# Pairwise feature interaction and top MLP of a recommendation model

A Trainium2 kernel in raw Bass, and a series of changes to it. Each change is traced through the code, then its result is given.

The kernel takes 2048 samples in eight chunks of 256, forms the 351 pairwise dot products of 27 feature rows per sample, and feeds them with the dense vector through four MLP layers and an output row. The tensor engine transposes weights and rows, computes Gram blocks into the four-bank `gram_ps` ring and layer products into `acc` and `side_ps`; each layer product is the sum of three float32r products of high and low parts. The scalar engine drains PSUM with bias and ReLU, and the vector and Pool engines split values into high and low parts and order the pair columns of `w0`. In the first chunk the vector engine moves each Gram block from `gram_ps` to `grams`; it is then spilled to DRAM and gathered back as pair rows. Every order between engines rests on counted semaphores, and some staging tensors share SBUF addresses with tensors written later, such as `w_raw` with `w_lo` and the `w0` staging area with `h_a`.

## The inputs

The reference program's inputs, by name, type and shape:

~~~text
r_bottom_output: float32 [2048, 27, 128]
r_bottom_mlp_output: float32 [2048, 128]
L0_rec_w0: float32 [1024, 480]
L0_rec_b0: float32 [1024]
L0_rec_w1: float32 [1024, 1024]
L0_rec_b1: float32 [1024]
L0_rec_w2: float32 [512, 1024]
L0_rec_b2: float32 [512]
L0_rec_w3: float32 [256, 512]
L0_rec_b3: float32 [256]
L0_rec_w_out: float32 [1, 256]
L0_rec_b_out: float32 [1]
~~~

## The kernel

This version passes the check below.

~~~python
from contextlib import ExitStack
import concourse.bass as bass
from concourse import mybir
F32 = mybir.dt.float32
F32R = mybir.dt.float32r
ALU = mybir.AluOpType
ACT = mybir.ActivationFunctionType
BATCH, FEATS, DIM = 2048, 27, 128
PAIRS = FEATS * (FEATS - 1) // 2
LAYERS = [(DIM + PAIRS + 1, 1024), (1024, 1024), (1024, 512), (512, 256)]
P = 128
CHUNK = 256
CHUNKS = BATCH // CHUNK
GROUP = 4
RUN = CHUNK // GROUP
GROUP_ROWS = GROUP * FEATS
QUAD = 32
UNIT_GROUPS = 4
UNIT_COLS = UNIT_GROUPS * GROUP_ROWS
UNITS = RUN // UNIT_GROUPS
ROWS_RING = 8
K_TILES = [-(-k // P) for k, _ in LAYERS]
M_TILES = [m // P for _, m in LAYERS]
TILE0 = [sum(K_TILES[j] * M_TILES[j] for j in range(n)) for n in range(5)]
W0_GROUPS = TILE0[1] // 4
W_GROUPS = TILE0[4] // 4 + 1
W0_ALL, SMALL, W1_ALL = list(range(W0_GROUPS)), [W0_GROUPS], list(range(9, 25))
W2_ALL, W3_ALL = list(range(25, 33)), list(range(33, 35))
ORDER = W0_ALL + SMALL + W1_ALL + W2_ALL + W3_ALL
BEFORE_CHUNK = ORDER.index(W1_ALL[0])
HIGH, LOW, ALL = (0, 1), (2,), (0, 1, 2)
FIRST_SLOT = [sum(M_TILES[:n]) for n in range(4)]
SLOTS = sum(M_TILES)
LAST_LAYER = [(0, 0, 3, HIGH), (1, 0, 3, HIGH), (0, 3, 4, HIGH), (1, 3, 4, HIGH), (0, 0, 4, LOW), (1, 0, 4, LOW)]
ACC_RING, GRAM_RING, TURN_RING, UNIT_BANKS = 3, 4, 4, 2
XT_RING, UNIT_LAG = 4, 1
assert ACC_RING + 1 + GRAM_RING == 8
RING_OF = [n % 3 for n in range(SLOTS - 1)] + [1]
HOOK, FIRST_HOOK, UNITS_A_HOOK = 36, 6, 2
W1_HOOK, FIRST_UNIT = 2, 6
AHEAD, AHEAD_HOOK = 2, 48
AHEAD_UNITS = AHEAD * UNITS_A_HOOK
FULL_ROWS = 112
EARLY_SLOTS = 8
OUT_HOOK, EARLY_TILES = 1, 4
def groups_for(layer, m):
    first = ORDER.index([W0_ALL, W1_ALL, W2_ALL, W3_ALL][layer][0])
    return first + (m + 1) * K_TILES[layer] // 4
def slot_before(slot, first):
    def bank(of):
        return ACC_RING if first and of == ACC_RING else RING_OF[of % SLOTS]
    for of in range(slot - 1, -1 if first else slot - 1 - SLOTS, -1):
        if bank(of) == bank(slot):
            return of
    return None
def slot_of(layer, m):
    return FIRST_SLOT[layer] + m
PIECES = [(0, 9, 14, 0), (9, 4, 14, P), (13, 5, 13, P + 56), (18, 8, 13, 2 * P)]
PIECES_OF = [sum(q // P == t for _, _, _, q in PIECES) for t in range(3)]
BAND = [(q + i * nk, nk) for f, nf, nk, q in PIECES for i in range(nf)]
PAD_ROW, TILE_ROWS = 2 * P + 8 * 13, [9 * 14, 4 * 14 + 5 * 13, 8 * 13 + 1]
assert sum(nk for _, nk in BAND) == PAIRS and len(BAND) == FEATS - 1
def band_of_rows():
    out = []
    for a in range(1, FEATS):
        place = []
        for b in range(a):
            flat = min(x for x in (b * FEATS + a, a * FEATS + b) if 1 <= x % (FEATS + 1) <= BAND[x // (FEATS + 1)][1])
            place.append(BAND[flat // (FEATS + 1)][0] + flat % (FEATS + 1) - 1)
        b = 0
        while b < a:
            n = 1
            while b + n < a and place[b + n] - place[b + n - 1] == (place[b + 1] - place[b]) > 0:
                n += 1
            out.append((a * (a - 1) // 2 + b, n, place[b], place[b + 1] - place[b] if n > 1 else 1))
            b += n
    return out
ROW_RUNS = band_of_rows()
assert len({q + i * d for _, n, q, d in ROW_RUNS for i in range(n)}) == PAIRS
def unit_steps(n, ahead):
    steps = []
    for i in range(UNITS_A_HOOK):
        if n < UNITS // UNITS_A_HOOK:
            steps.append(("raw", ahead, n * UNITS_A_HOOK + i))
    for i in range(UNITS_A_HOOK):
        if n >= UNIT_LAG:
            steps.append(("gram", ahead, (n - UNIT_LAG) * UNITS_A_HOOK + i))
    return steps
UNIT_HOOKS = UNITS // UNITS_A_HOOK + UNIT_LAG
def first_steps():
    steps = []
    for u in range(0, UNITS + 2, 2):
        if u < UNITS:
            steps += [("turn", u), ("turn", u + 1)]
        if u:
            steps += [("early", u - 2), ("early", u - 1)]
    return steps + [("spill",), ("gather",), ("mlp",)] + [("weights", n) for n in range(BEFORE_CHUNK)]
def first_hooks():
    places = [FIRST_UNIT + 5 * i for i in range(UNIT_HOOKS)]
    hooks = [[] for _ in range(3 * sum(K_TILES[n] * M_TILES[n] for n in range(3)) // FIRST_HOOK)]
    for n in range(BEFORE_CHUNK, W_GROUPS):
        hooks[W1_HOOK + 2 * (n - BEFORE_CHUNK)].append(("weights", n))
    for u, place in enumerate(places):
        hooks[place] += unit_steps(u, 1)
    assert places[-1] < AHEAD_HOOK
    for n in range(AHEAD):
        hooks[AHEAD_HOOK + 6 * n] += unit_steps(n, 2)
    return hooks
def hooks_of(now, ahead):
    hooks = [unit_steps(n, 1) for n in range(AHEAD, UNIT_HOOKS)] if now else []
    if ahead:
        hooks += [[] for _ in range(len(hooks), 3 * TILE0[2] // HOOK)] + [unit_steps(n, 2) for n in range(AHEAD)]
    return hooks
def chunk_steps(now, ahead, first):
    steps, done = [], 0
    hooks = first_hooks() if first else hooks_of(now, ahead)
    every = FIRST_HOOK if first else HOOK
    hooks.reverse()
    def products(layer, m, k, k1, parts):
        nonlocal done
        while k < k1:
            n = k1 - k
            n = max(1, min(n, (every - done % every) // len(parts)))
            steps.append(("mm", layer, m, k, k + n, parts))
            k += n
            done += len(parts) * n
            passed = done % every < len(parts) * n
            if passed and hooks:
                steps.extend(hooks.pop())
            if passed and done // every == OUT_HOOK:
                steps.append(("out",))
    if first:
        steps += [("mm", 0, m, 0, 1, ALL) for m in range(EARLY_TILES)]
        steps += [("pairs", 0)]
    for layer in range(3):
        for m in range(M_TILES[layer]):
            if (layer, m) == (2, 2) and now:
                steps.append(("mlp",))
            k = 1 if first and layer == 0 and m < EARLY_TILES else 0
            for parts in (HIGH, LOW) if m == 0 else (ALL,):
                products(layer, m, k, K_TILES[layer], parts)
    assert not any(hooks)
    if now:
        steps.append(("pairs", 1))
    steps += [("mm", 3) + piece for piece in LAST_LAYER]
    return steps
def steps_of(c):
    fixed = isinstance(c, int)
    return chunk_steps(not (fixed and c == CHUNKS - 1), not (fixed and c >= CHUNKS - 2), fixed and c == 0)
def dlrm_program(nc, x, x_mlp, w0, b0, w1, b1, w2, b2, w3, b3, w_out, b_out, y):
    weights = [w0, w1, w2, w3]
    biases = [b0, b1, b2, b3]
    with ExitStack() as ctx:
        def sb(name, shape, dt=F32):
            return ctx.enter_context(nc.sbuf_tensor(name, shape, dt))
        def sem(name):
            return ctx.enter_context(nc.semaphore(name))
        def shared(*specs):
            with ExitStack() as inner:
                return [inner.enter_context(nc.sbuf_tensor(n, s, F32)) for n, s in specs]
        w_hi = sb("w_hi", [P, TILE0[4] * P], F32R)
        w_raw, = shared(("w_raw", [P, TILE0[4] * P]))
        w_lo = sb("w_lo", [P, TILE0[4] * P], F32R)
        x0 = sb("x0", [P, 4, 2, CHUNK], F32R)
        pairs = sb("pairs", [P, 3, CHUNK])
        h_full = sb("h_full", [P, 2, CHUNK])
        stage_w0, = shared(("stage_w0", [P, 8, LAYERS[0][0]]))
        _, weighted = shared(("weighted_gap", [P, 5 * 2 * CHUNK]), ("weighted", [P, CHUNK]))
        h_a = sb("h_a", [P, 8, 2, CHUNK], F32R)
        early_rows, = shared(("early_rows", [P, EARLY_SLOTS, UNIT_GROUPS, DIM]))
        h_b = sb("h_b", [P, 8, 2, CHUNK], F32R)
        rows = sb("rows", [P, ROWS_RING, UNIT_GROUPS, DIM])
        mlp_rows = sb("mlp_rows", [P, 2, P])
        xt = sb("xt", [P, XT_RING, UNIT_GROUPS, GROUP * QUAD])
        grams = sb("grams", [P, FEATS, RUN])
        ident = sb("ident", [P, P])
        stage_small, = shared(("stage_small", [24, P]))
        y_row = sb("y_row", [1, CHUNK])
        small_t = sb("small_t", [P, 24])
        ones = sb("ones", [P, 1], F32R)
        bout = sb("bout", [1, 1])
        acc = ctx.enter_context(nc.psum_tensor("acc", [P, ACC_RING, 512], F32))
        side_ps = ctx.enter_context(nc.psum_tensor("side_ps", [P, 512], F32))
        gram_ps = ctx.enter_context(nc.psum_tensor("gram_ps", [P, GRAM_RING, 512], F32))
        small_loaded = sem("small_loaded")
        w0_loaded = sem("w0_loaded")
        w0_in_order = sem("w0_in_order")
        w1_loaded = [sem(f"w1_loaded{i}") for i in range(4)]
        w2_loaded = [sem(f"w2_loaded{i}") for i in range(2)]
        w3_loaded = sem("w3_loaded")
        early_loaded = [sem(f"early_loaded{i}") for i in range(UNITS)]
        rows_loaded = [sem(f"rows_loaded{i}") for i in range(ROWS_RING)]
        mlp_loaded = sem("mlp_loaded")
        ident_ready = sem("ident_ready")
        pairs_zeroed = sem("pairs_zeroed")
        xt_zeroed = sem("xt_zeroed")
        w_turned = sem("w_turned")
        w_hi_done = sem("w_hi_done")
        w_done = sem("w_done")
        turned = sem("turned")
        xt_done = sem("xt_done")
        gram_done = sem("gram_done")
        grams_done = sem("grams_done")
        spilled = sem("spilled")
        gathered = [sem(f"gathered{t}") for t in range(3)]
        pairs_hi_done = sem("pairs_hi_done")
        pairs_done = sem("pairs_done")
        filled = sem("filled")
        drained = sem("drained")
        high_done = sem("high_done")
        split_done = sem("split_done")
        mlp_turned = sem("mlp_turned")
        mlp_hi_done = sem("mlp_hi_done")
        mlp_done = sem("mlp_done")
        weighed = sem("weighed")
        summed_hi_done = sem("summed_hi_done")
        summed_done = sem("summed_done")
        out_filled = sem("out_filled")
        out_drained = sem("out_drained")
        y_stored = sem("y_stored")
        step_n, step_u, step_c = FEATS * DIM, UNIT_GROUPS * GROUP * FEATS * DIM, CHUNK * FEATS * DIM
        full_dims = [[UNIT_GROUPS * DIM, FULL_ROWS], [DIM, UNIT_GROUPS], [1, DIM]]
        x_full = bass.AP(x.tensor, 0, [[step_c, CHUNKS - 1], [step_u, UNITS]] + full_dims)
        block_dims = [[FEATS * DIM, UNIT_GROUPS * GROUP], [1, QUAD]]
        x_blocks = [bass.AP(x.tensor, QUAD * q, [[step_c, CHUNKS], [step_u, UNITS], [DIM, QUAD]] + block_dims)
                    for q in range(DIM // QUAD)]
        mlp_view = x_mlp.rearrange("(c t p) d -> c p t d", t=2, p=P)
        y_view = y.rearrange("(c n) o -> c o n", n=CHUNK)
        blocks = nc.dram_tensor("blocks", (QUAD, FEATS, CHUNK), F32).ap()
        def split_count(c, slot):
            return c * FIRST_SLOT[3] + slot + 1
        def slot_count(c, slot):
            return c * SLOTS + slot + 1
        def acc_slot(c, slot):
            if isinstance(c, int) and c == 0 and slot == ACC_RING:
                return side_ps[:, 0:CHUNK]
            return acc[:, RING_OF[slot], 0:CHUNK]
        def turned_bank(u):
            return side_ps if u % TURN_RING == ACC_RING else acc[:, u % TURN_RING]
        mlp_bank = side_ps[:, 0:CHUNK]
        out_bank = side_ps[0:1, CHUNK:]
        def in_tile(layer, k, part):
            src = x0 if layer == 0 else h_b if layer == 2 else h_a
            return src[:, k, part, :]
        def weight(part, layer, m, k):
            t = TILE0[layer] + m * K_TILES[layer] + k
            return part[:, t * P:(t + 1) * P]
        def weight_bank(n):
            return gram_ps[:, n % GRAM_RING if n < BEFORE_CHUNK else UNIT_BANKS + n % 2, :]
        def raw_rows(n):
            k = 512 if n == 0 else LAYERS[n][0]
            return w_raw[:, TILE0[n] * P:TILE0[n + 1] * P].rearrange("p (m k) -> p m k", k=k)
        def samples(d, u, j, s):
            if isinstance(d, int) and d == 0:
                at = GROUP_ROWS * j + FEATS * s
                return xt[:, u % XT_RING].rearrange("p j n -> p (j n)")[:, at:at + QUAD]
            return xt[:, u % XT_RING, j, QUAD * s:QUAD * (s + 1)]
        def early_xt(u):
            return xt[:, u % XT_RING].rearrange("p j n -> p (j n)")[:, 0:UNIT_COLS].rearrange("p (q h) -> p q h", h=UNIT_GROUPS)
        def gram_found(d, u):
            bank = u % GRAM_RING if isinstance(d, int) and d == 0 else u % UNIT_BANKS
            return gram_ps[:, bank, 0:P].rearrange("p (j f) -> p j f", f=QUAD)[:, :, 0:FEATS]
        def gram_place(u):
            return grams[:, :, u * UNIT_GROUPS:(u + 1) * UNIT_GROUPS].rearrange("p g j -> p j g")
        def turned_cols(u):
            return turned_bank(u)[:, 0:UNIT_COLS].rearrange("p (h q) -> p q h", h=UNIT_GROUPS)
        def spill_quad(engine, s):
            engine.dma_start(blocks[:, :, s * RUN:(s + 1) * RUN], grams[QUAD * s:QUAD * (s + 1)]).then_inc(spilled, 16)
        def gather_piece(engine, f, nf, nk, q):
            src = bass.AP(blocks.tensor, ((FEATS + 1) * f + 1) * CHUNK, [[(FEATS + 1) * CHUNK, nf], [CHUNK, nk], [1, CHUNK]])
            engine.dma_start(pairs[q % P:q % P + nf * nk, q // P], src).then_inc(gathered[q // P], 16)
        def early_rows_of(u):
            if u < EARLY_SLOTS:
                return early_rows[:, u]
            u -= EARLY_SLOTS
            return rows[:, u]
        def tile_of_group(g):
            return 4 * (g if g < W0_GROUPS else g - 1)
        def cols(ap):
            return ap.rearrange("p (s i) -> p s i", s=GROUP)
        def by_sample(ap):
            return ap.rearrange("p (i s) -> p s i", s=GROUP)
        block = ctx.enter_context(nc.Block())
        @block.sync
        def _(sp):
            def load_early(u):
                sp.dma_start(early_rows_of(u)[0:FULL_ROWS], x_full[0, u]).then_inc(early_loaded[u], 16)
            def load_rows(d, u):
                if isinstance(d, int) and d == 1 and u < ROWS_RING:
                    sp.wait_ge(turned, EARLY_SLOTS + u + 1)
                else:
                    sp.wait_ge(xt_done, d * UNITS + u + 1 - ROWS_RING)
                r = u % ROWS_RING
                for q in range(DIM // QUAD):
                    dst = rows[QUAD * q:QUAD * (q + 1), r].rearrange("p j (a i) -> p (j a) i", i=QUAD)
                    if isinstance(d, int) and d == CHUNKS - 1:
                        n = FEATS if u == UNITS - 1 else QUAD
                        src = bass.AP(x.tensor, d * step_c + u * step_u + QUAD * q, [[DIM, n]] + block_dims)
                        sp.dma_start(dst[0:n], src).then_inc(rows_loaded[r], 16)
                    else:
                        sp.dma_start(dst, x_blocks[q][d, u]).then_inc(rows_loaded[r], 16)
            def load_weights(layer, w, m0, m1, loaded):
                sp.dma_start(raw_rows(layer)[:, m0:m1, :],
                             w.rearrange("(m p) k -> p m k", p=P)[:, m0:m1, :]).then_inc(loaded, 16)
            def spill(d, quads=range(GROUP)):
                sp.wait_ge(grams_done, d * UNITS + UNITS)
                for s in quads:
                    spill_quad(sp, s)
            def gather(d, pieces=PIECES):
                sp.wait_ge(spilled, (d + 1) * GROUP * 16)
                if isinstance(d, int) and d == 0:
                    sp.wait_ge(pairs_zeroed, 1)
                for piece in pieces:
                    gather_piece(sp, *piece)
            def load_mlp(d):
                sp.dma_start(mlp_rows[:, :, :], mlp_view[d]).then_inc(mlp_loaded, 16)
            def store_y(c):
                sp.wait_ge(out_drained, c + 1)
                sp.dma_start(y_view[c], y_row[:, :]).then_inc(y_stored, 16)
            def chunk(c):
                sp.wait_ge(mlp_turned, c + 1)
                load_mlp(c + 1)
                start = isinstance(c, int) and c == 0
                for u in range(ROWS_RING if start else ROWS_RING + AHEAD_UNITS, UNITS):
                    load_rows(c + 1, u)
                    if u == UNITS - 4 and not start:
                        store_y(c - 1)
                more = not (isinstance(c, int) and c == CHUNKS - 2)
                if more:
                    for u in range(ROWS_RING):
                        load_rows(c + 2, u)
                spill(c + 1)
                gather(c + 1)
                if more:
                    for u in range(ROWS_RING, ROWS_RING + AHEAD_UNITS):
                        load_rows(c + 2, u)
            w0_rows = w0.rearrange("(m p) k -> p m k", p=P)
            for u in range(UNITS):
                load_early(u)
            sp.dma_start(stage_w0[:, :, :], w0_rows).then_inc(w0_loaded, 16)
            load_mlp(0)
            r = 0
            for b, m in zip(biases + [w_out], M_TILES + [2]):
                src = b.rearrange("o (m p) -> (o m) p", p=P) if b is w_out else b.rearrange("(m p) -> m p", p=P)
                sp.dma_start(stage_small[r:r + m, :], src).then_inc(small_loaded, 16)
                r += m
            sp.dma_start(bout[:, :], b_out.rearrange("(o n) -> o n", o=1)).then_inc(small_loaded, 16)
            spill(0, (0, 1))
            gather(0, PIECES[0::2])
            for t in range(3):
                sp.wait_ge(gathered[t], 16 * PIECES_OF[t])
            load_weights(1, w1, 0, 2, w1_loaded[0])
            for u in range(ROWS_RING // 2):
                load_rows(1, u)
            for i in range(1, 4):
                load_weights(1, w1, 2 * i, 2 * i + 2, w1_loaded[i])
            for u in range(ROWS_RING // 2, ROWS_RING):
                load_rows(1, u)
            for i in range(2):
                load_weights(2, w2, 2 * i, 2 * i + 2, w2_loaded[i])
            load_weights(3, w3, 0, 2, w3_loaded)
            chunk(0)
            with sp.Fori(1, CHUNKS - 2) as c:
                chunk(c)
            chunk(CHUNKS - 2)
            store_y(CHUNKS - 2)
            store_y(CHUNKS - 1)
            sp.wait_ge(y_stored, 16 * CHUNKS)
        @block.gpsimd
        def _(pool):
            nc.gpsimd.memset(ident[:], 0.0).then_inc(ident_ready, 1)
            pool.wait_ge(ident_ready, 1)
            nc.gpsimd.affine_select(out=ident[:], in_=ident[:], compare_op=ALU.not_equal, fill=1.0, base=0,
                                    pattern=[[-1, P]], channel_multiplier=1).then_inc(ident_ready, 1)
            nc.gpsimd.memset(pairs[:], 0.0).then_inc(pairs_zeroed, 1)
            for t, n in enumerate(TILE_ROWS):
                nc.gpsimd.memset(raw_rows(0)[:, :, DIM + t * P + n:DIM + (t + 1) * P], 0.0)
            pool.wait_ge(w0_loaded, 16)
            ordered = raw_rows(0)[:, :, DIM:]
            for col, n, q, step in ROW_RUNS[0::2]:
                nc.gpsimd.tensor_copy(ordered[:, :, q:q + (n - 1) * step + 1:step], stage_w0[:, :, DIM + col:DIM + col + n])
            nc.gpsimd.tensor_copy(ordered[:, :, PAD_ROW:PAD_ROW + 1], stage_w0[:, :, DIM + PAIRS:]).then_inc(w0_in_order, 1)
            def split_low(c, layer, m):
                slot, h = slot_of(layer, m), h_b if layer == 1 else h_a
                pool.wait_ge(high_done, split_count(c, slot))
                nc.gpsimd.tensor_tensor(h[:, m, 1, :], h_full[:, slot % 2, :], h[:, m, 0, :].bitcast(F32),
                                        ALU.subtract).then_inc(split_done, 1)
            def chunk(c):
                for step in steps_of(c):
                    if step[0] == "mm":
                        _, layer, m, _, k1, parts = step
                        if k1 == K_TILES[layer] and 2 in parts and layer < 3:
                            split_low(c, layer, m)
            chunk(0)
            with pool.Fori(1, CHUNKS - 2) as c:
                chunk(c)
            chunk(CHUNKS - 2)
            chunk(CHUNKS - 1)
        @block.tensor
        def _(pe):
            def turn_weights(n):
                g, bank, ring = ORDER[n], weight_bank(n), GRAM_RING
                if n < ring:
                    pe.wait_ge(grams_done, UNITS + 1 - ring + n)
                elif n < BEFORE_CHUNK:
                    pe.wait_ge(w_done, n + 1 - ring)
                else:
                    pe.wait_ge(w_done, n - 1)
                if g == W0_GROUPS:
                    pe.wait_ge(small_loaded, 6 * 16)
                    last = nc.tensor.transpose(bank[:, 0:24], stage_small[0:24, :], ident[0:24, 0:24])
                    last.then_inc(w_turned, 1)
                    return
                if g < W0_GROUPS:
                    layer, m, part = 0, g, 0
                    if g == 0:
                        pe.wait_ge(w0_in_order, 2)
                        pe.wait_ge(w0_loaded, 16)
                else:
                    row, part = (g - W0_GROUPS - 1) // 2, (g - W0_GROUPS - 1) % 2
                    if row < 8:
                        layer, m, loaded = 1, row, w1_loaded[row // 2]
                    elif row < 12:
                        layer, m, loaded = 2, row - 8, w2_loaded[(row - 8) // 2]
                    else:
                        layer, m, part, loaded = 3, g - W3_ALL[0], 0, w3_loaded
                    if part == 0:
                        pe.wait_ge(loaded, 16)
                src = raw_rows(layer)[:, m, :]
                for k in range(4):
                    at = (4 * part + k) * P
                    cols_k = stage_w0[:, m, 0:DIM] if layer == 0 and k == 0 else src[:, at:at + P]
                    last = nc.tensor.transpose(bank[:, k * P:(k + 1) * P], cols_k, ident[:])
                last.then_inc(w_turned, 1)
            def turn_rows(u, src):
                for j in range(UNIT_GROUPS):
                    last = nc.tensor.transpose(turned_bank(u)[:, j * GROUP_ROWS:(j + 1) * GROUP_ROWS],
                                               src[0:GROUP_ROWS, j, :], ident[0:GROUP_ROWS, 0:GROUP_ROWS])
                last.then_inc(turned, 1)
            def turn_early(u):
                pe.wait_ge(early_loaded[u], 16)
                if u >= TURN_RING:
                    pe.wait_ge(xt_done, u + 1 - TURN_RING)
                turn_rows(u, early_rows_of(u))
            def gram(d, u):
                pe.wait_ge(xt_done, d * UNITS + u + 1)
                if isinstance(d, int) and d == 0 and u == 0:
                    pe.wait_ge(xt_zeroed, 1)
                if isinstance(d, int) and d == 0:
                    if u >= GRAM_RING:
                        pe.wait_ge(grams_done, u + 1 - GRAM_RING)
                elif isinstance(d, int) and d == 1 and u < UNIT_BANKS:
                    if u == 0:
                        pe.wait_ge(w_done, BEFORE_CHUNK)
                else:
                    pe.wait_ge(grams_done, d * UNITS + u + 1 - UNIT_BANKS)
                for j in range(UNIT_GROUPS):
                    for s in range(GROUP):
                        at, one = slice(QUAD * s, QUAD * (s + 1)), samples(d, u, j, s)
                        last = nc.tensor.matmul(gram_found(d, u)[at, j], one, one[:, 0:FEATS],
                                                start=True, stop=True, tile_position=(0, QUAD * s))
                last.then_inc(gram_done, 1)
            def turn_mlp(d):
                pe.wait_ge(mlp_loaded, (d + 1) * 16)
                if isinstance(d, int) and d == 0:
                    pe.wait_ge(xt_done, UNITS)
                else:
                    pe.wait_ge(mlp_done, d)
                if isinstance(d, int) and d == 1:
                    pe.wait_ge(w_done, W_GROUPS)
                for t in range(2):
                    last = nc.tensor.transpose(mlp_bank[:, t * P:(t + 1) * P], mlp_rows[:, t, :], ident[:])
                last.then_inc(mlp_turned, 1)
            def products(c, layer, m, k0, k1, parts):
                slot = slot_of(layer, m)
                if k0 == 0 and 0 in parts:
                    if isinstance(c, int) and c == 0:
                        pe.wait_ge(w_done, W0_GROUPS if layer == 0 and m >= 4 else groups_for(layer, m))
                    of = slot_before(slot, isinstance(c, int) and c == 0)
                    if of is not None:
                        pe.wait_ge(drained, slot_count(c, of))
                for k in range(k0, k1):
                    if layer == 0 and m == 0:
                        if k == 0:
                            pe.wait_ge(mlp_done, c + 1)
                        else:
                            pe.wait_ge(pairs_done if 2 in parts else pairs_hi_done, c * 3 + k)
                    if layer > 0 and m == 0:
                        pe.wait_ge(split_done if 2 in parts else high_done, split_count(c, slot_of(layer - 1, k)))
                    for n in parts:
                        wp, xp = ((w_hi, 0), (w_lo, 0), (w_hi, 1))[n]
                        last = nc.tensor.matmul(acc_slot(c, slot), weight(wp, layer, m, k), in_tile(layer, k, xp),
                                                start=(k == 0 and n == 0), stop=(k == K_TILES[layer] - 1 and n == 2))
                if k1 == K_TILES[layer] and 2 in parts:
                    last.then_inc(filled, 1)
            def out_row(c):
                if not (isinstance(c, int) and c == 0):
                    pe.wait_ge(out_drained, c)
                if isinstance(c, int) and c == CHUNKS - 1:
                    for m in range(2):
                        pe.wait_ge(drained, slot_count(c, slot_of(3, m)))
                        last = nc.tensor.matmul(out_bank, small_t[:, SLOTS + m:SLOTS + m + 1], h_full[:, m, :],
                                                start=(m == 0), stop=(m == 1))
                    last.then_inc(out_filled, 1)
                    return
                pe.wait_ge(summed_done, c + 1)
                for part in range(2):
                    last = nc.tensor.matmul(out_bank, ones[:], h_a[:, 4, part, :], start=(part == 0), stop=(part == 1))
                last.then_inc(out_filled, 1)
            def chunk(c):
                for step in steps_of(c):
                    if step[0] == "mm":
                        products(c, *step[1:])
                    elif step[0] == "gram":
                        gram(c + step[1], step[2])
                    elif step[0] == "weights":
                        turn_weights(step[1])
                    elif step[0] == "out" and not (isinstance(c, int) and c == 0):
                        out_row(c - 1)
                    elif step[0] == "mlp":
                        turn_mlp(c + 1)
            pe.wait_ge(ident_ready, 2)
            for step in first_steps():
                if step[0] == "turn":
                    turn_early(step[1])
                elif step[0] == "early":
                    gram(0, step[1])
                elif step[0] == "weights":
                    turn_weights(step[1])
                elif step[0] == "mlp":
                    turn_mlp(0)
            for c in range(CHUNKS):
                chunk(c)
            out_row(CHUNKS - 1)
        @block.scalar
        def _(act):
            def weights_hi(n):
                g, bank = ORDER[n], weight_bank(n)
                act.wait_ge(w_turned, n + 1)
                t = tile_of_group(g)
                if g == W0_GROUPS:
                    last = nc.scalar.activation(small_t[:], bank[:, 0:24], ACT.Copy)
                else:
                    last = nc.scalar.activation(w_hi[:, t * P:(t + 4) * P], bank, ACT.Copy)
                last.then_inc(w_hi_done, 1)
            def early_copy(u):
                act.wait_ge(turned, u + 1)
                if u >= XT_RING:
                    act.wait_ge(gram_done, u + 1 - XT_RING)
                nc.scalar.activation(early_xt(u), turned_cols(u), ACT.Copy).then_inc(xt_done, 1)
            def move_gram(d, u):
                act.wait_ge(gram_done, d * UNITS + u + 1)
                if u == 0:
                    act.wait_ge(spilled, d * GROUP * 16)
                nc.scalar.activation(gram_place(u), gram_found(d, u), ACT.Copy).then_inc(grams_done, 1)
            def drain(c, layer, m):
                slot = slot_of(layer, m)
                act.wait_ge(filled, slot_count(c, slot))
                if isinstance(c, int) and c == 0 and slot == 0:
                    act.wait_ge(w_hi_done, BEFORE_CHUNK)
                if slot >= 2:
                    act.wait_ge(split_done, split_count(c, slot) - 2)
                elif not (isinstance(c, int) and c == 0):
                    act.wait_ge(weighed, 2 * c - 1 + slot)
                nc.scalar.activation(h_full[:, slot % 2, :], acc_slot(c, slot), ACT.Relu,
                                     bias=small_t[:, slot:slot + 1]).then_inc(drained, 1)
            def mlp_hi(d):
                act.wait_ge(mlp_turned, d + 1)
                nc.scalar.activation(cols(x0[:, 0, 0, :]), by_sample(mlp_bank), ACT.Copy).then_inc(mlp_hi_done, 1)
            def pairs_hi(d):
                for t in range(3):
                    act.wait_ge(gathered[t], (d + 1) * 16 * PIECES_OF[t])
                    nc.scalar.activation(x0[:, 1 + t, 0, :], pairs[:, t, :], ACT.Copy).then_inc(pairs_hi_done, 1)
            def out_row(c):
                act.wait_ge(out_filled, c + 1)
                if not (isinstance(c, int) and c == 0):
                    act.wait_ge(y_stored, c * 16)
                nc.scalar.activation(by_sample(y_row[:, :]), cols(out_bank), ACT.Identity,
                                     bias=bout[:, :]).then_inc(out_drained, 1)
            def chunk(c):
                for step in steps_of(c):
                    if step[0] == "mm":
                        _, layer, m, _, k1, parts = step
                        if k1 == K_TILES[layer] and 2 in parts:
                            drain(c, layer, m)
                    elif step[0] == "gram":
                        move_gram(c + step[1], step[2])
                    elif step[0] == "weights":
                        weights_hi(step[1])
                    elif step[0] == "mlp":
                        mlp_hi(c + 1)
                    elif step[0] == "pairs":
                        pairs_hi(c + step[1])
                    elif step[0] == "out" and not (isinstance(c, int) and c == 0):
                        out_row(c - 1)
            for step in first_steps():
                if step[0] == "turn":
                    early_copy(step[1])
                elif step[0] == "spill":
                    act.wait_ge(grams_done, UNITS)
                    for s in (2, 3):
                        spill_quad(nc.scalar, s)
                elif step[0] == "gather":
                    act.wait_ge(spilled, GROUP * 16)
                    act.wait_ge(pairs_zeroed, 1)
                    for piece in PIECES[1::2]:
                        gather_piece(nc.scalar, *piece)
                elif step[0] == "weights":
                    weights_hi(step[1])
                elif step[0] == "mlp":
                    mlp_hi(0)
            chunk(0)
            with act.Fori(1, CHUNKS - 2) as c:
                chunk(c)
            chunk(CHUNKS - 2)
            chunk(CHUNKS - 1)
            out_row(CHUNKS - 1)
        @block.vector
        def _(dve):
            def weights_lo(n):
                g, bank = ORDER[n], weight_bank(n)
                dve.wait_ge(w_hi_done, n + 1)
                t = tile_of_group(g)
                if g == W0_GROUPS:
                    last = nc.vector.tensor_scalar(ones[:], ident[:, 0:1], 0.0, 1.0, ALU.mult, ALU.add)
                else:
                    a, b = t * P, (t + 4) * P
                    last = nc.vector.tensor_tensor(w_lo[:, a:b], bank, w_hi[:, a:b].bitcast(F32), ALU.subtract)
                last.then_inc(w_done, 1)
            def turn_raw(d, u):
                r = u % ROWS_RING
                dve.wait_ge(rows_loaded[r], ((d - 1) * (UNITS // ROWS_RING) + u // ROWS_RING + 1) * 64)
                dve.wait_ge(gram_done, d * UNITS + u + 1 - XT_RING)
                nc.vector.transpose(xt[:, u % XT_RING].rearrange("p j n -> p (j n)"),
                                    rows[:, r].rearrange("p j n -> p (j n)")).then_inc(xt_done, 1)
            def early_move(u):
                dve.wait_ge(gram_done, u + 1)
                nc.vector.tensor_copy(gram_place(u), gram_found(0, u)).then_inc(grams_done, 1)
            def order_w0():
                dve.wait_ge(w0_loaded, 16)
                ordered = raw_rows(0)[:, :, DIM:]
                for col, n, q, step in ROW_RUNS[1::2]:
                    last = nc.vector.tensor_copy(ordered[:, :, q:q + (n - 1) * step + 1:step], stage_w0[:, :, DIM + col:DIM + col + n])
                last.then_inc(w0_in_order, 1)
            def split_high(c, layer, m):
                slot, h = slot_of(layer, m), h_b if layer == 1 else h_a
                dve.wait_ge(drained, slot_count(c, slot))
                nc.vector.tensor_copy(h[:, m, 0, :], h_full[:, slot % 2, :]).then_inc(high_done, 1)
            def weigh(c, m):
                slot = slot_of(3, m)
                full, w = h_full[:, slot % 2, :], small_t[:, SLOTS + m:SLOTS + m + 1]
                dve.wait_ge(drained, slot_count(c, slot))
                if m == 0:
                    nc.vector.tensor_scalar(weighted[:], full, w, None, ALU.mult).then_inc(weighed, 1)
                    return
                dve.wait_ge(weighed, 2 * c + 1)
                nc.vector.scalar_tensor_tensor(weighted[:], full, w, weighted[:], ALU.mult,
                                               ALU.add).then_inc(weighed, 1)
                dve.wait_ge(weighed, 2 * c + 2)
                nc.vector.tensor_copy(h_a[:, 4, 0, :], weighted[:]).then_inc(summed_hi_done, 1)
                dve.wait_ge(summed_hi_done, c + 1)
                nc.vector.tensor_tensor(h_a[:, 4, 1, :], weighted[:], h_a[:, 4, 0, :].bitcast(F32),
                                        ALU.subtract).then_inc(summed_done, 1)
            def mlp_lo(d):
                dve.wait_ge(mlp_hi_done, d + 1)
                nc.vector.tensor_tensor(cols(x0[:, 0, 1, :]), by_sample(mlp_bank), cols(x0[:, 0, 0, :].bitcast(F32)),
                                        ALU.subtract).then_inc(mlp_done, 1)
            def pairs_lo(d):
                for t in range(3):
                    dve.wait_ge(pairs_hi_done, d * 3 + t + 1)
                    nc.vector.tensor_tensor(x0[:, 1 + t, 1, :], pairs[:, t, :], x0[:, 1 + t, 0, :].bitcast(F32),
                                            ALU.subtract).then_inc(pairs_done, 1)
            def chunk(c):
                for step in steps_of(c):
                    if step[0] == "mm":
                        _, layer, m, _, k1, parts = step
                        if k1 == K_TILES[layer] and 2 in parts:
                            if layer < 3:
                                split_high(c, layer, m)
                            elif not (isinstance(c, int) and c == CHUNKS - 1):
                                weigh(c, m)
                    elif step[0] == "raw":
                        turn_raw(c + step[1], step[2])
                    elif step[0] == "weights":
                        weights_lo(step[1])
                    elif step[0] == "mlp":
                        mlp_lo(c + 1)
                    elif step[0] == "pairs":
                        pairs_lo(c + step[1])
            nc.vector.memset(xt.rearrange("p r j n -> p r (j n)")[:, :, UNIT_COLS:UNIT_COLS + QUAD], 0.0).then_inc(xt_zeroed, 1)
            for step in first_steps():
                if step[0] == "early":
                    early_move(step[1])
                elif step[0] == "spill":
                    order_w0()
                elif step[0] == "weights":
                    weights_lo(step[1])
                elif step[0] == "mlp":
                    mlp_lo(0)
            chunk(0)
            with dve.Fori(1, CHUNKS - 2) as c:
                chunk(c)
            chunk(CHUNKS - 2)
            chunk(CHUNKS - 1)
_INS = ['r_bottom_output', 'r_bottom_mlp_output', 'L0_rec_w0', 'L0_rec_b0', 'L0_rec_w1', 'L0_rec_b1', 'L0_rec_w2',
        'L0_rec_b2', 'L0_rec_w3', 'L0_rec_b3', 'L0_rec_w_out', 'L0_rec_b_out']
_OUTS = [((2048, 1), 'float32')]
def kernel(**inputs):
    import numpy as _np
    import concourse.bacc as _bacc
    from concourse import mybir as _mybir
    from concourse.bass_utils import run_bass_kernel_spmd as _run
    nc = _bacc.Bacc("TRN2", target_bir_lowering=False, num_devices=1, dynamic_dma_scratch_size=2048)
    arrays, args = {}, []
    for name in _INS:
        a = _np.ascontiguousarray(inputs[name])
        arrays[f"in_{name}_dram"] = a
        args.append(nc.dram_tensor(f"in_{name}_dram", a.shape, _mybir.dt.from_np(a.dtype), kind="ExternalInput").ap())
    for i, (shape, dtype) in enumerate(_OUTS):
        dt = _mybir.dt.from_np(_np.dtype(dtype))
        args.append(nc.dram_tensor(f"out_{i}_dram", shape, dt, kind="ExternalOutput").ap())
    dlrm_program(nc, *args)
    r = _run(nc, [arrays], core_ids=[0])
    return r.results[0]["out_0_dram"]
~~~

## The check

Each version is built for the chip and then run in the instruction-level simulator with its race detector on. The run must end, and the outputs must be finite and agree with the reference within bounds. A version can fail by a data race (a PSUM bank conflict among them), a semaphore race, a deadlock, NaN or inf, wrong values, a read of memory that it has not written, or a refusal by the build. The simulator fills memory that was never written with NaN and refuses most reads of bytes that still belong to an earlier tile.

## Change 1, to the kernel above

~~~diff
--- before.py
+++ after.py
@@ -164,7 +164,7 @@
         x0 = sb("x0", [P, 4, 2, CHUNK], F32R)
         pairs = sb("pairs", [P, 3, CHUNK])
         h_full = sb("h_full", [P, 2, CHUNK])
-        stage_w0, = shared(("stage_w0", [P, 8, LAYERS[0][0]]))
+        stage_pairs, = shared(("stage_pairs", [P, 8, PAIRS + 1]))
         _, weighted = shared(("weighted_gap", [P, 5 * 2 * CHUNK]), ("weighted", [P, CHUNK]))
         h_a = sb("h_a", [P, 8, 2, CHUNK], F32R)
         early_rows, = shared(("early_rows", [P, EARLY_SLOTS, UNIT_GROUPS, DIM]))
@@ -183,8 +183,9 @@
         side_ps = ctx.enter_context(nc.psum_tensor("side_ps", [P, 512], F32))
         gram_ps = ctx.enter_context(nc.psum_tensor("gram_ps", [P, GRAM_RING, 512], F32))
         small_loaded = sem("small_loaded")
-        w0_loaded = sem("w0_loaded")
+        w0_pairs_loaded = sem("w0_pairs_loaded")
         w0_in_order = sem("w0_in_order")
+        w0_dense_loaded = sem("w0_dense_loaded")
         w1_loaded = [sem(f"w1_loaded{i}") for i in range(4)]
         w2_loaded = [sem(f"w2_loaded{i}") for i in range(2)]
         w3_loaded = sem("w3_loaded")
@@ -337,7 +338,8 @@
             w0_rows = w0.rearrange("(m p) k -> p m k", p=P)
             for u in range(UNITS):
                 load_early(u)
-            sp.dma_start(stage_w0[:, :, :], w0_rows).then_inc(w0_loaded, 16)
+            sp.dma_start(stage_pairs[:, :, :], w0_rows[:, :, DIM:]).then_inc(w0_pairs_loaded, 16)
+            sp.dma_start(raw_rows(0)[:, :, 0:DIM], w0_rows[:, :, 0:DIM]).then_inc(w0_dense_loaded, 16)
             load_mlp(0)
             r = 0
             for b, m in zip(biases + [w_out], M_TILES + [2]):
@@ -375,11 +377,11 @@
             nc.gpsimd.memset(pairs[:], 0.0).then_inc(pairs_zeroed, 1)
             for t, n in enumerate(TILE_ROWS):
                 nc.gpsimd.memset(raw_rows(0)[:, :, DIM + t * P + n:DIM + (t + 1) * P], 0.0)
-            pool.wait_ge(w0_loaded, 16)
+            pool.wait_ge(w0_pairs_loaded, 16)
             ordered = raw_rows(0)[:, :, DIM:]
             for col, n, q, step in ROW_RUNS[0::2]:
-                nc.gpsimd.tensor_copy(ordered[:, :, q:q + (n - 1) * step + 1:step], stage_w0[:, :, DIM + col:DIM + col + n])
-            nc.gpsimd.tensor_copy(ordered[:, :, PAD_ROW:PAD_ROW + 1], stage_w0[:, :, DIM + PAIRS:]).then_inc(w0_in_order, 1)
+                nc.gpsimd.tensor_copy(ordered[:, :, q:q + (n - 1) * step + 1:step], stage_pairs[:, :, col:col + n])
+            nc.gpsimd.tensor_copy(ordered[:, :, PAD_ROW:PAD_ROW + 1], stage_pairs[:, :, PAIRS:]).then_inc(w0_in_order, 1)
             def split_low(c, layer, m):
                 slot, h = slot_of(layer, m), h_b if layer == 1 else h_a
                 pool.wait_ge(high_done, split_count(c, slot))
@@ -415,7 +417,7 @@
                     layer, m, part = 0, g, 0
                     if g == 0:
                         pe.wait_ge(w0_in_order, 2)
-                        pe.wait_ge(w0_loaded, 16)
+                        pe.wait_ge(w0_dense_loaded, 16)
                 else:
                     row, part = (g - W0_GROUPS - 1) // 2, (g - W0_GROUPS - 1) % 2
                     if row < 8:
@@ -429,8 +431,7 @@
                 src = raw_rows(layer)[:, m, :]
                 for k in range(4):
                     at = (4 * part + k) * P
-                    cols_k = stage_w0[:, m, 0:DIM] if layer == 0 and k == 0 else src[:, at:at + P]
-                    last = nc.tensor.transpose(bank[:, k * P:(k + 1) * P], cols_k, ident[:])
+                    last = nc.tensor.transpose(bank[:, k * P:(k + 1) * P], src[:, at:at + P], ident[:])
                 last.then_inc(w_turned, 1)
             def turn_rows(u, src):
                 for j in range(UNIT_GROUPS):
@@ -637,10 +638,10 @@
                 dve.wait_ge(gram_done, u + 1)
                 nc.vector.tensor_copy(gram_place(u), gram_found(0, u)).then_inc(grams_done, 1)
             def order_w0():
-                dve.wait_ge(w0_loaded, 16)
+                dve.wait_ge(w0_pairs_loaded, 16)
                 ordered = raw_rows(0)[:, :, DIM:]
                 for col, n, q, step in ROW_RUNS[1::2]:
-                    last = nc.vector.tensor_copy(ordered[:, :, q:q + (n - 1) * step + 1:step], stage_w0[:, :, DIM + col:DIM + col + n])
+                    last = nc.vector.tensor_copy(ordered[:, :, q:q + (n - 1) * step + 1:step], stage_pairs[:, :, col:col + n])
                 last.then_inc(w0_in_order, 1)
             def split_high(c, layer, m):
                 slot, h = slot_of(layer, m), h_b if layer == 1 else h_a
~~~

The change loads `w0` in two DMAs, the pair columns into `stage_pairs` and the dense columns straight into `raw_rows(0)`, each with its own semaphore. Two things are to be checked: whether `w0_dense_loaded` orders the dense DMA before every transpose and later `w_lo` write on those bytes, and whether every read of `stage_pairs` uses the shifted columns and ends before `h_a` overwrites it.

The DMA into `raw_rows(0)[:, :, 0:DIM]` gives `w0_dense_loaded` its 16 increments; the Trainium skill, page "DMA: Bandwidth & Descriptors", states that only the full 16 means all data has landed. `pe.wait_ge(w0_dense_loaded, 16)` stands at group 0, ahead of all eight layer-0 groups on the tensor engine. `w_lo` lies over `w_raw`: `weights_lo(n)` writes columns 512n to 512n + 511, row n of `raw_rows(0)`, after `w_hi_done` n + 1, which follows `w_turned` n + 1 from that row's last transpose. Both orders hold.

`stage_pairs` is filled from `w0_rows[:, :, DIM:]`, so pair column `col` sits at index `col`, and `stage_pairs[:, :, PAIRS:]` is column 351, the last of 352. Its 2816 floats lie inside the 4096 of `h_a`. The last copies on Pool and the vector engine, both strict FIFO queues, bring `w0_in_order` to 2, awaited at group 0. The first `h_a` write, `split_high(0, 0, 0)`, needs `drained` 1 and so `filled` 1, from products issued behind that wait, when every read has ended.

Verdict: it passes the check.

Result: the version passed the check.

## Change 2, on top of change 1

This one passes the check and is taken as given; later changes start from it.

~~~diff
--- before.py
+++ after.py
@@ -41,7 +41,7 @@
 AHEAD, AHEAD_HOOK = 2, 48
 AHEAD_UNITS = AHEAD * UNITS_A_HOOK
 FULL_ROWS = 112
-EARLY_SLOTS = 8
+EARLY_SLOTS, FILL = 8, 4
 OUT_HOOK, EARLY_TILES = 1, 4
 def groups_for(layer, m):
     first = ORDER.index([W0_ALL, W1_ALL, W2_ALL, W3_ALL][layer][0])
@@ -461,6 +461,9 @@
                         last = nc.tensor.matmul(gram_found(d, u)[at, j], one, one[:, 0:FEATS],
                                                 start=True, stop=True, tile_position=(0, QUAD * s))
                 last.then_inc(gram_done, 1)
+            def keep_clock(u):
+                for n in range(FILL):
+                    nc.tensor.transpose(gram_ps[:, u % GRAM_RING, (1 + n % 3) * P:(2 + n % 3) * P], ident[:], ident[:])
             def turn_mlp(d):
                 pe.wait_ge(mlp_loaded, (d + 1) * 16)
                 if isinstance(d, int) and d == 0:
~~~

## Change 3, on top of change 2

~~~diff
--- before.py
+++ after.py
@@ -529,6 +529,8 @@
                     turn_early(step[1])
                 elif step[0] == "early":
                     gram(0, step[1])
+                    if step[1] % 2 and step[1] < UNITS - 1:
+                        keep_clock(step[1])
                 elif step[0] == "weights":
                     turn_weights(step[1])
                 elif step[0] == "mlp":
~~~

The change calls `keep_clock` after `gram(0, u)` for each odd early unit but the last, so transposes of `ident` go into columns from `P` up of that unit's bank. Two things are to be checked: whether those transposes are ordered against the read of the same `gram_ps` bank by `early_move`, and whether they leave the columns read through `gram_found` intact.

On the tensor engine `last.then_inc(gram_done, 1)` closes `gram(0, u)`, and for u = 1, 3, ..., 13 `keep_clock(u)` follows with `FILL` = 4 transposes into bank `u % GRAM_RING`, partitions 0 to 127. The gram of unit 1 brings `gram_done` to 2. On the vector engine `early_move(1)` waits `dve.wait_ge(gram_done, u + 1)`, which is 2, and copies `gram_found(0, 1)` out of `gram_ps` bank 1, partitions 0 to 127. Count 2 is reached while the four transposes into bank 1 are still behind that matmul, so the copy and the transposes have no order between them.

`gram_found` reads inside columns 0 to 127, and the transposes write columns 128 to 511, so the bytes stay intact. That does not separate the accesses: the Trainium skill, page "PSUM — Partial Sum Buffer", states that a different address in the same bank and quadrant still collides, that the hardware does not arbitrate, and that colliding readers mostly get wrong data. The unordered use of bank 1 in all four quadrants is a data race.

Verdict: it fails with a data race.

Result: the version failed with a data race.

~~~text
PsumBankConflict: PSUM bank conflict (core 0): DVE READ(gram_ps) and the earlier PE WRITE(gram_ps) both use PSUM bank 5, partitions 0-31, and nothing orders them: the earlier instruction is PE instruction #52 and engine DVE is only synchronized with PE instructions through #48. Two engines may not access one 2048-byte PSUM bank within the same 32-partition quadrant at the same time, reads included and whether or not their bytes overlap (here partitions 0-127 on PE and 0-127 on DVE): the bank is one single-ported RAM per partition and the hardware does not arbitrate. On trn2 the NEFF runs to completion and NRT reports TRAINIUM_NC_ERROR_TYPE_PSUM_COLLISION (NRT_EXEC_COMPLETED_WITH_ERR, code 1004), a colliding read can return corrupted data and a colliding Activation or DVE write is mostly dropped; measured for every pairing of a PE write, an Activation read or write and a DVE read or write in one block, clean across quadrants and across banks. Order the two with a semaphore wait, or put them on different banks. (neuron-cc's scheduler fences such pairs, in a pass concourse does not run; Tile serializes the accesses to each PSUM bank.)
[cut]
~~~

## Change 4, on top of change 2

~~~diff
--- before.py
+++ after.py
@@ -443,27 +443,29 @@
                 if u >= TURN_RING:
                     pe.wait_ge(xt_done, u + 1 - TURN_RING)
                 turn_rows(u, early_rows_of(u))
+            def keep_clock(u):
+                for n in range(FILL):
+                    nc.tensor.transpose(gram_ps[:, u % GRAM_RING, (n % 4) * P:(n % 4 + 1) * P], ident[:], ident[:])
             def gram(d, u):
-                pe.wait_ge(xt_done, d * UNITS + u + 1)
-                if isinstance(d, int) and d == 0 and u == 0:
-                    pe.wait_ge(xt_zeroed, 1)
                 if isinstance(d, int) and d == 0:
                     if u >= GRAM_RING:
                         pe.wait_ge(grams_done, u + 1 - GRAM_RING)
+                    if u % 2 == 0:
+                        keep_clock(u)
                 elif isinstance(d, int) and d == 1 and u < UNIT_BANKS:
                     if u == 0:
                         pe.wait_ge(w_done, BEFORE_CHUNK)
                 else:
                     pe.wait_ge(grams_done, d * UNITS + u + 1 - UNIT_BANKS)
+                pe.wait_ge(xt_done, d * UNITS + u + 1)
+                if isinstance(d, int) and d == 0 and u == 0:
+                    pe.wait_ge(xt_zeroed, 1)
                 for j in range(UNIT_GROUPS):
                     for s in range(GROUP):
                         at, one = slice(QUAD * s, QUAD * (s + 1)), samples(d, u, j, s)
                         last = nc.tensor.matmul(gram_found(d, u)[at, j], one, one[:, 0:FEATS],
                                                 start=True, stop=True, tile_position=(0, QUAD * s))
                 last.then_inc(gram_done, 1)
-            def keep_clock(u):
-                for n in range(FILL):
-                    nc.tensor.transpose(gram_ps[:, u % GRAM_RING, (1 + n % 3) * P:(2 + n % 3) * P], ident[:], ident[:])
             def turn_mlp(d):
                 pe.wait_ge(mlp_loaded, (d + 1) * 16)
                 if isinstance(d, int) and d == 0:
~~~

The change makes `gram` wait for its bank before `xt_done` and, for even units of the first chunk, calls `keep_clock` between the two to transpose `ident` across the whole bank. Two things are to be checked: whether the later matmuls overwrite every element that `gram_found` reads, and whether `early_move` has finished with the `gram_ps` bank before the transposes write it.

`keep_clock(u)` fills columns 0 to 511 of bank u % 4 with `FILL` = 4 transposes. Behind it come the 16 matmuls of `gram`: pair (j, s) writes partitions 32s to 32s + 31 and columns 32j to 32j + 26 with `start=True`, which overwrites. `gram_found` spans 128 partitions and four groups of 27 columns, the union of those outputs. The Trainium skill, page "TensorE: Matmul & The Clock Gate", states that MATMULs start and complete in program order, so every element read comes from a gram matmul.

`keep_clock(u)` is called for u = 0, 2, ..., 14, in banks 0 and 2. Units 0 and 2 are the first users of these banks. From u = 4 on, `pe.wait_ge(grams_done, u + 1 - GRAM_RING)` stands ahead: u - 3 increments are `early_move(0)` to `early_move(u - 4)`, and unit u - 4 used the bank before. `early_move(u)` waits for `gram_done` u + 1, raised by the last matmul behind the transposes. Each read of the bank is thus ordered against them on both sides.

Verdict: it passes the check.

Result: the version passed the check.
